# Layer-0 feed-forward: fp16 hi/lo split of the down projection, a pairwise sum of squares, and semaphore recycling moved into that phase

A Trainium2 kernel in raw Bass, reviewed for correctness before it was run.

## The reference

~~~python
import numpy as np
import jax
import jax.numpy as jnp
def _softmax(x, axis=-1):
    return jax.nn.softmax(x, axis=axis)
def _gelu(x):
    return jax.nn.gelu(x, approximate=True)
def _silu(x):
    return jax.nn.silu(x)
def _sigmoid(x):
    return jax.nn.sigmoid(x)
def _layernorm(x, axis=-1, eps=1e-05):
    m = jnp.mean(x, axis=axis, keepdims=True)
    v = jnp.var(x, axis=axis, keepdims=True)
    return (x - m) / jnp.sqrt(v + eps)
def _scatter_add(tgt, idx, src, axis=0):
    return tgt.at[idx].add(src)
def _segment_sum(src, seg, n):
    return jax.ops.segment_sum(src, seg, n)
kernel_name = 'mk_recurrent_d2_jaxref_r8_d6f01c'
def setup_inputs(seed: int=0):
    np.random.seed(seed)
    _w = jnp.asarray
    def _L0_attn_setup():
        import jax, jax.numpy as jnp
        import numpy as np
        DIM = 128
        DIM_HEAD = 128
        HEADS = 8
        DIM_INNER = DIM_HEAD * HEADS
        key = jax.random.key(seed)
        k_x, k_qkv, k_out = jax.random.split(key, 3)
        x = jax.random.normal(k_x, (2, 256, DIM), dtype=jnp.float32)
        gamma = jnp.ones((DIM,), dtype=jnp.float32)
        w_qkv = jax.random.uniform(k_qkv, (DIM_INNER * 3, DIM), dtype=jnp.float32, minval=-1.0, maxval=1.0) / np.sqrt(DIM)
        w_out = jax.random.uniform(k_out, (DIM, DIM_INNER), dtype=jnp.float32, minval=-1.0, maxval=1.0) / np.sqrt(DIM_INNER)
        return {'x': x, 'gamma': gamma, 'w_qkv': w_qkv, 'w_out': w_out}
    _L0_attn_in = _L0_attn_setup()
    def _L0_ffn_setup():
        import jax, jax.numpy as jnp
        import numpy as np
        EPS = 1e-08
        def _ternary_linear(x, w):
            alpha = jnp.mean(jnp.abs(w))
            w_t = jnp.sign(w) * (jnp.abs(w) > 0.5 * alpha).astype(w.dtype)
            w_q = w + jax.lax.stop_gradient(w_t - w)
            d = x.shape[-1]
            rms = jnp.sqrt(jnp.sum(x * x, axis=-1, keepdims=True)) / jnp.sqrt(jnp.asarray(d, x.dtype))
            x_norm = x / (rms + EPS)
            return jnp.einsum('bsd,fd->bsf', x_norm, w_q)
        key = jax.random.key(seed)
        k1, k2, k3 = jax.random.split(key, 3)
        d_model, d_ff = (128, 512)
        B, S = (4, 512)
        x = jax.random.normal(k1, (B, S, d_model), dtype=jnp.float32)
        w_up = jax.random.normal(k2, (d_ff, d_model), dtype=jnp.float32) * 0.02
        w_down = jax.random.normal(k3, (d_model, d_ff), dtype=jnp.float32) * 0.02
        return {'x': x, 'w_up': w_up, 'w_down': w_down}
    _L0_ffn_in = _L0_ffn_setup()
    def _L1_attn_setup():
        import jax, jax.numpy as jnp
        import numpy as np
        H = 16
        E = 128
        D = E // H
        M = 128
        EPS = 1e-12
        key = jax.random.key(seed)
        ks = jax.random.split(key, 12)
        s = 0.02
        B, S = (8, 128)
        return {'hidden_states': jax.random.normal(ks[0], (B, S, E), jnp.float32), 'Wq': jax.random.normal(ks[1], (E, E), jnp.float32) * s, 'bq': jnp.zeros((E,), jnp.float32), 'Wk': jax.random.normal(ks[2], (E, E), jnp.float32) * s, 'bk': jnp.zeros((E,), jnp.float32), 'Wv': jax.random.normal(ks[3], (E, E), jnp.float32) * s, 'bv': jnp.zeros((E,), jnp.float32), 'dist_emb': jax.random.normal(ks[4], (2 * M - 1, D), jnp.float32) * s, 'Wo': jax.random.normal(ks[5], (E, E), jnp.float32) * s, 'bo': jnp.zeros((E,), jnp.float32), 'ln_gamma': jnp.ones((E,), jnp.float32), 'ln_beta': jnp.zeros((E,), jnp.float32)}
    _L1_attn_in = _L1_attn_setup()
    def _L1_ffn_setup():
        import jax, jax.numpy as jnp
        import numpy as np
        B, S, D = (2, 256, 128)
        E, K, F = (16, 2, 64)
        FS = 128
        key = jax.random.key(seed)
        ks = jax.random.split(key, 8)
        def w(k, shape, fan_in):
            return jax.random.normal(k, shape, jnp.float32) / np.sqrt(fan_in).astype(np.float32)
        return {'x': jax.random.normal(ks[0], (B, S, D), jnp.float32), 'Wr': w(ks[1], (D, E), D), 'Wg': w(ks[2], (E, D, F), D), 'Wu': w(ks[3], (E, D, F), D), 'Wd': w(ks[4], (E, F, D), F), 'Sg': w(ks[5], (D, FS), D), 'Su': w(ks[6], (D, FS), D), 'Sd': w(ks[7], (FS, D), FS)}
    _L1_ffn_in = _L1_ffn_setup()
    _d = {'L0_attn_x': _L0_attn_in['x'], 'L0_attn_gamma': _L0_attn_in['gamma'], 'L0_attn_w_qkv': _L0_attn_in['w_qkv'], 'L0_attn_w_out': _L0_attn_in['w_out'], 'L0_ffn_w_up': _L0_ffn_in['w_up'], 'L0_ffn_w_down': _L0_ffn_in['w_down'], 'L1_attn_Wq': _L1_attn_in['Wq'], 'L1_attn_bq': _L1_attn_in['bq'], 'L1_attn_Wk': _L1_attn_in['Wk'], 'L1_attn_bk': _L1_attn_in['bk'], 'L1_attn_Wv': _L1_attn_in['Wv'], 'L1_attn_bv': _L1_attn_in['bv'], 'L1_attn_dist_emb': _L1_attn_in['dist_emb'], 'L1_attn_Wo': _L1_attn_in['Wo'], 'L1_attn_bo': _L1_attn_in['bo'], 'L1_attn_ln_gamma': _L1_attn_in['ln_gamma'], 'L1_attn_ln_beta': _L1_attn_in['ln_beta'], 'L1_ffn_Wr': _L1_ffn_in['Wr'], 'L1_ffn_Wg': _L1_ffn_in['Wg'], 'L1_ffn_Wu': _L1_ffn_in['Wu'], 'L1_ffn_Wd': _L1_ffn_in['Wd'], 'L1_ffn_Sg': _L1_ffn_in['Sg'], 'L1_ffn_Su': _L1_ffn_in['Su'], 'L1_ffn_Sd': _L1_ffn_in['Sd']}
    _x0 = _d['L0_attn_x']
    _d['L0_attn_x'] = jax.random.normal(jax.random.fold_in(jax.random.key(seed), 1), (8, 512, 128), dtype=_x0.dtype)
    del _x0
    return _d
def reference(L0_attn_x, L0_attn_gamma, L0_attn_w_qkv, L0_attn_w_out, L0_ffn_w_up, L0_ffn_w_down, L1_attn_Wq, L1_attn_bq, L1_attn_Wk, L1_attn_bk, L1_attn_Wv, L1_attn_bv, L1_attn_dist_emb, L1_attn_Wo, L1_attn_bo, L1_attn_ln_gamma, L1_attn_ln_beta, L1_ffn_Wr, L1_ffn_Wg, L1_ffn_Wu, L1_ffn_Wd, L1_ffn_Sg, L1_ffn_Su, L1_ffn_Sd):
    def _L0_attn_ref(x, gamma, w_qkv, w_out):
        import jax, jax.numpy as jnp
        import numpy as np
        DIM = 128
        DIM_HEAD = 128
        HEADS = 8
        DIM_INNER = DIM_HEAD * HEADS
        scale_norm = DIM ** 0.5
        scale_attn = DIM_HEAD ** (-0.5)
        l2 = jnp.sqrt(jnp.sum(x * x, axis=-1, keepdims=True))
        xn = x / jnp.maximum(l2, 1e-12) * scale_norm * gamma
        qkv = jnp.einsum('bnc,fc->bnf', xn, w_qkv)
        b, n, _ = qkv.shape
        qkv = qkv.reshape(b, n, 3, HEADS, DIM_HEAD)
        q, k, v = (qkv[:, :, 0], qkv[:, :, 1], qkv[:, :, 2])
        q = q * scale_attn
        sim = jnp.einsum('bihd,bjhd->bhij', q, k)
        causal_mask = jnp.triu(jnp.ones((n, n), dtype=bool), k=1)
        neg = -jnp.finfo(sim.dtype).max
        sim = jnp.where(causal_mask, neg, sim)
        attn = jax.nn.softmax(sim, axis=-1)
        out = jnp.einsum('bhij,bjhd->bihd', attn, v)
        out = out.reshape(b, n, DIM_INNER)
        return jnp.einsum('bnf,cf->bnc', out, w_out)
    def _L0_ffn_ref(x, w_up, w_down):
        import jax, jax.numpy as jnp
        import numpy as np
        EPS = 1e-08
        def _ternary_linear(x, w):
            alpha = jnp.mean(jnp.abs(w))
            w_t = jnp.sign(w) * (jnp.abs(w) > 0.5 * alpha).astype(w.dtype)
            w_q = w + jax.lax.stop_gradient(w_t - w)
            d = x.shape[-1]
            rms = jnp.sqrt(jnp.sum(x * x, axis=-1, keepdims=True)) / jnp.sqrt(jnp.asarray(d, x.dtype))
            x_norm = x / (rms + EPS)
            return jnp.einsum('bsd,fd->bsf', x_norm, w_q)
        h = jax.nn.gelu(_ternary_linear(x, w_up), approximate=False)
        return _ternary_linear(h, w_down)
    def _L1_attn_ref(hidden_states, Wq, bq, Wk, bk, Wv, bv, dist_emb, Wo, bo, ln_gamma, ln_beta):
        import jax, jax.numpy as jnp
        import numpy as np
        H = 16
        E = 128
        D = E // H
        M = 128
        EPS = 1e-12
        B, S, _ = hidden_states.shape
        def heads(x):
            return x.reshape(B, S, H, D).transpose(0, 2, 1, 3)
        q = heads(hidden_states @ Wq + bq)
        k = heads(hidden_states @ Wk + bk)
        v = heads(hidden_states @ Wv + bv)
        scores = jnp.einsum('bhqd,bhkd->bhqk', q, k)
        pos_l = jnp.arange(S)[:, None]
        pos_r = jnp.arange(S)[None, :]
        dist_idx = pos_l - pos_r + M - 1
        pos_emb = dist_emb[dist_idx]
        rel_q = jnp.einsum('bhld,lrd->bhlr', q, pos_emb)
        rel_k = jnp.einsum('bhrd,lrd->bhlr', k, pos_emb)
        scores = (scores + rel_q + rel_k) / jnp.sqrt(jnp.asarray(D, scores.dtype))
        probs = jax.nn.softmax(scores, axis=-1)
        ctx = jnp.einsum('bhqk,bhkd->bhqd', probs, v)
        ctx = ctx.transpose(0, 2, 1, 3).reshape(B, S, E)
        h = ctx @ Wo + bo + hidden_states
        mu = jnp.mean(h, axis=-1, keepdims=True)
        var = jnp.mean(jnp.square(h - mu), axis=-1, keepdims=True)
        out = (h - mu) * jax.lax.rsqrt(var + EPS) * ln_gamma + ln_beta
        return out
    def _L1_ffn_ref(x, Wr, Wg, Wu, Wd, Sg, Su, Sd):
        import jax, jax.numpy as jnp
        import numpy as np
        B, S, D = (2, 256, 128)
        E, K, F = (16, 2, 64)
        FS = 128
        b, s, d = x.shape
        T = b * s
        xf = x.reshape(T, d)
        shared = jax.nn.silu(xf @ Sg) * (xf @ Su) @ Sd
        probs = jax.nn.softmax(xf @ Wr, axis=-1)
        topk_p, topk_i = jax.lax.top_k(probs, K)
        n_exp = Wr.shape[1]
        cw = jnp.zeros((T, n_exp), x.dtype).at[jnp.arange(T)[:, None], topk_i].add(topk_p)
        def step(acc, ew):
            wg, wu, wd, c = ew
            y = jax.nn.silu(xf @ wg) * (xf @ wu) @ wd
            return (acc + y * c[:, None], None)
        routed, _ = jax.lax.scan(step, jnp.zeros_like(xf), (Wg, Wu, Wd, cw.T))
        return (routed + shared).reshape(b, s, d)
    x = L0_attn_x
    xn = _layernorm(x, axis=-1)
    s = _L0_attn_ref(xn, L0_attn_gamma, L0_attn_w_qkv, L0_attn_w_out)
    g = _silu(_L0_ffn_ref(xn, L0_ffn_w_up, L0_ffn_w_down))
    x = x + s * g
    xn = _layernorm(x, axis=-1)
    s = _L1_attn_ref(xn, L1_attn_Wq, L1_attn_bq, L1_attn_Wk, L1_attn_bk, L1_attn_Wv, L1_attn_bv, L1_attn_dist_emb, L1_attn_Wo, L1_attn_bo, L1_attn_ln_gamma, L1_attn_ln_beta)
    g = _silu(_L1_ffn_ref(xn, L1_ffn_Wr, L1_ffn_Wg, L1_ffn_Wu, L1_ffn_Wd, L1_ffn_Sg, L1_ffn_Su, L1_ffn_Sd))
    x = x + s * g
    return x
_drawn_inputs = setup_inputs
def setup_inputs(seed=0):
    import zlib
    import numpy as np
    out = dict(_drawn_inputs(seed))
    spreads = {'L0_attn_gamma': (1.0, 0.2),
     'L1_attn_bq': (0.0, 0.8),
     'L1_attn_bk': (0.0, 0.8),
     'L1_attn_bv': (0.0, 0.8),
     'L1_attn_bo': (0.0, 0.319),
     'L1_attn_ln_gamma': (1.0, 0.2),
     'L1_attn_ln_beta': (0.0, 0.292)}
    factors = {'L1_attn_Wq': 8.0,
     'L1_attn_Wk': 8.0,
     'L1_attn_Wv': 8.0,
     'L1_attn_dist_emb': 8.0,
     'L1_attn_Wo': 8.0}
    for name, (base, spread) in spreads.items():
        noise = np.random.default_rng([zlib.crc32(name.encode()), seed]).standard_normal(out[name].shape)
        drawn = base * np.exp(spread * noise) if base else spread * noise
        out[name] = jnp.asarray(drawn.astype(out[name].dtype))
    for name, factor in factors.items():
        out[name] = (out[name] * factor).astype(out[name].dtype)
    return out
~~~

## The kernel before

This version passed the check below.

Parts that the change does not touch are left out, as marked.

~~~python
from contextlib import ExitStack
import concourse.bass as bass
from concourse import mybir
F32 = mybir.dt.float32
F16 = mybir.dt.float16
BF16 = mybir.dt.bfloat16
ALU = mybir.AluOpType
ACT = mybir.ActivationFunctionType
AX = mybir.AxisListType
P = 128
BATCH, SEQ, DIM = 8, 512, 128
TOK = BATCH * SEQ
TILES = TOK // P
LT = SEQ // P
CH = 4
CT = TILES // CH
H0 = 8
FF = 512
FT = FF // P
H1, D1 = 16, 8
HG = 8
NHG = H1 // HG
DE = D1 + 1
DV = DE + D1
Q_STACK = (0, 0, 1, 1)
K_STACK = (0, 1, 0, 1)
M_REL = 128
NDIST = 2 * M_REL - 1
JG = 4
NA_ = SEQ // JG
TW = 2 * SEQ - JG
TOFF = SEQ - JG
NEXP, FE, PAIRS = 16, 64, 8
QK_SCALE = 64.0
SM0 = float(P) ** -0.5
SM1 = float(D1) ** -0.5
NEG = -1.0e30
def flat(ap):
    return ap.rearrange("p a b -> p (a b)")
def bc_last(col, n):
    return col.unsqueeze(2).to_broadcast([col.shape[0], col.shape[1], n])
def bc_mid(row, a):
    return row.unsqueeze(1).to_broadcast([row.shape[0], a, row.shape[1]])
def build(nc, ins, out):
    ctx = ExitStack()
    with ctx:
        def sb(name, shape, dt=F32, stack=ctx):
            return stack.enter_context(nc.sbuf_tensor(name, shape, dt))
        def pb(name, shape, dt=F32, stack=ctx):
            return stack.enter_context(nc.psum_tensor(name, shape, dt))
        live = []
        def sem(name):
            live.append(nc.alloc_semaphore(name=name))
            return live[-1]
        def renew_semaphores():
            nc.all_engine_barrier()
            nc.clear_and_free_semaphores(list(live))
            live.clear()
            nc.all_engine_barrier()
        def scratch(name, shape, dt):
            return nc.dram_tensor(name, shape, dt, kind="Internal").ap()
        X = sb("X", [P, TILES, DIM])
        S = sb("S", [P, TILES, DIM])
        ident = sb("ident", [P, P])
        ident_bf = sb("ident_bf", [P, P], BF16)
        ones_bf = sb("ones_bf", [P, P], BF16)
        q_d = scratch("q_stack", (H1, D1, 4, TOK), F16)
        k_d = scratch("k_stack", (H1, D1, 4, TOK), F16)
        qx_d = scratch("q_groups", (H1, D1, 4, BATCH, SEQ), F16)
        kx_d = scratch("k_groups", (H1, D1, 4, BATCH, SEQ), F16)
        xn_d = scratch("xn_keep", (TOK, DIM), F32)
        v_d = scratch("v_split", (TOK, H1 * DV), F16)
        rb_d = scratch("rel_bound", (TOK, H1), F32)
        ctx_d = scratch("context", (TOK, DIM), F32)
        layer0(nc, sb, pb, sem, ins, X, S, ident, ident_bf, ones_bf)
        renew_semaphores()
        layer1(nc, sb, pb, sem, ins, out, X, S, ident, ident_bf, ones_bf, (q_d, k_d, qx_d, kx_d, v_d, rb_d, ctx_d, xn_d))
def norm_stats(dve, nc, step, src, dst, sq, mean, var, c):
    t = slice(c * CT, (c + 1) * CT)
    step(nc.vector.tensor_reduce(mean[:, t], src[:, t, :], AX.X, ALU.add))
    step(nc.vector.tensor_scalar(mean[:, t], mean[:, t], 1.0 / DIM, None, ALU.mult))
    step(nc.vector.tensor_tensor(dst[:, t, :], src[:, t, :], bc_last(mean[:, t], DIM), ALU.subtract))
    step(nc.vector.tensor_tensor(sq[:, :, :], dst[:, t, :], dst[:, t, :], ALU.mult))
    step(nc.vector.tensor_reduce(var[:, t], sq[:, :, :], AX.X, ALU.add))
def wait_for(eng, s, value):
    if not isinstance(value, int) or value > 0:
        eng.wait_ge(s, value)
class Chain:
    def __init__(self, eng, s):
        self.eng, self.s, self.n = eng, s, 0
    def __call__(self, ins):
        self.n += 1
        ins.then_inc(self.s, 1)
        self.eng.wait_ge(self.s, self.n)
def layer0(nc, sb, pb, sem, ins, X, S, ident, ident_bf, ones_bf):
    with ExitStack() as st:
        ZH = sb("ZH", [P, TOK], F16, st)
        ZL = sb("ZL", [P, TOK], F16, st)
        UH = sb("UH", [P, TOK], F16, st)
        UL = sb("UL", [P, TOK], F16, st)
        MH = sb("MH", [P, H0, P], F16, st)
        ML = sb("ML", [P, H0, P], F16, st)
        NH = sb("NH", [P, H0, P], F16, st)
        NL = sb("NL", [P, H0, P], F16, st)
        cmask = sb("cmask", [P, 2, P], BF16, st)
        wupT = sb("wupT", [P, FF], F32, st)
        wdnT = sb("wdnT", [P, FT, P], F32, st)
        l0_prepare(nc, sb, pb, sem, ins, X, S, ident, ident_bf, ones_bf,
                   ZH, ZL, UH, UL, MH, ML, NH, NL, cmask, wupT, wdnT)
        l0_attention(nc, sb, pb, sem, S, ident_bf, ones_bf, ZH, ZL, MH, ML, NH, NL, cmask)
        l0_ffn(nc, sb, pb, sem, X, S, UH, UL, wupT, wdnT)
def l0_prepare(nc, sb, pb, sem, ins, X, S, ident, ident_bf, ones_bf,
               ZH, ZL, UH, UL, MH, ML, NH, NL, cmask, wupT, wdnT):
    with ExitStack() as st:
        XC = sb("XC", [P, TILES, DIM], F32, st)
        Z = sb("Z", [P, 2, CT, DIM], F32, st)
        U = sb("U", [P, 2, CT, DIM], F32, st)
        sq = sb("sq0", [P, CT, DIM], F32, st)
        mean = sb("mean0", [P, TILES], F32, st)
        var = sb("var0", [P, TILES], F32, st)
        rstd = sb("rstd0", [P, TILES], F32, st)
        l2 = sb("l2", [P, TILES], F32, st)
        za = sb("za", [P, TILES], F32, st)
        ub = sb("ub", [P, TILES], F32, st)
        gamma = sb("gamma", [P, DIM], F32, st)
        wqkv = sb("wqkv", [P, 3 * H0, P], F32, st)
        woT = sb("woT", [P, H0, P], F32, st)
        cmf = sb("cmf", [P, 2, P], F32, st)
        eps = sb("eps0", [P, 1], F32, st)
        tp = [pb(f"tp{i}", [P, 512], F32, st) for i in range(4)]
        wp = [pb(f"wp{i}", [P, 512], F32, st) for i in range(2)]
        x_in = [sem(f"x_in{c}") for c in range(CH)]
# ... lines 133 to 141 left out
        with nc.Block() as block:
            @block.sync
            def _(sp):
# ... lines 145 to 148 left out
                sp.dma_start(woT[:, :, :], ins["w_outT"].rearrange("(k d) c -> d k c", d=P)).then_inc(w_in, 16)
                sp.dma_start(wupT[:, :], ins["w_upT"]).then_inc(k_in, 16)
                sp.dma_start(wdnT[:, :, :], ins["w_downT"].rearrange("(k f) c -> f k c", f=P)).then_inc(k_in, 16)
            @block.gpsimd
            def _(pool):
                nc.gpsimd.memset(ones_bf[:, :], 1.0).then_inc(pool_ok, 1)
                nc.gpsimd.memset(S[:, :, :], 0.0).then_inc(s_zero, 1)
                pool.wait_ge(k_in, 16 * 4)
                nc.gpsimd.tensor_copy(ident_bf[:, :], ident[:, :]).then_inc(pool_ok, 1)
                nc.gpsimd.tensor_copy(cmask[:, :, :], cmf[:, :, :]).then_inc(pool_ok, 1)
            @block.vector
            def _(dve):
                step = Chain(dve, dve_step)
                nc.vector.memset(eps[:, :], 1e-5).then_inc(eps_ok, 1)
                for c in range(CH):
# ... lines 164 to 170 left out
                    step(nc.vector.tensor_tensor(sq[:, :, :], XC[:, t, :], XC[:, t, :], ALU.mult))
                    nc.vector.tensor_reduce(l2[:, t], sq[:, :, :], AX.X, ALU.add).then_inc(l2_in, 1)
                    dve.wait_ge(l2_ok, c + 1)
                    step(nc.vector.tensor_scalar(za[:, t], l2[:, t], 1e-12, DIM ** -0.5, ALU.max, ALU.mult))
# ... lines 175 to 186 left out
                    for i in range(4):
# ... lines 188 to 191 left out
                        nc.vector.tensor_tensor(lo[:, o:o + 512], tp[i][:, :], hi[:, o:o + 512],
                                                ALU.subtract).then_inc(tp_lo, 1)
                for n in range(4):
                    lo, hi = (ML, MH) if n < 2 else (NL, NH)
                    h = 4 * (n % 2)
                    dve.wait_ge(wp_hi, n + 1)
                    nc.vector.scalar_tensor_tensor(out=flat(lo[:, h:h + 4, :]), in0=wp[n % 2][:, :],
                                                   scalar=QK_SCALE, in1=flat(hi[:, h:h + 4, :]),
                                                   op0=ALU.mult, op1=ALU.subtract).then_inc(wp_lo, 1)
            @block.scalar
            def _(act):
                act.dma_start(ident[:, :], ins["identity"]).then_inc(k_in, 16)
                act.dma_start(cmf[:, :, :], ins["causal"].rearrange("k p c -> p k c")).then_inc(k_in, 16)
                act.dma_start(gamma[:, :], ins["gamma"].partition_broadcast(P)).then_inc(g_in, 16)
# ... lines 206 to 245 left out
def l0_attention(nc, sb, pb, sem, S, ident_bf, ones_bf, ZH, ZL, MH, ML, NH, NL, cmask):
    AUX = ((3,), (0, 2), (1,))
    AUX_OFF = {3: 0, 0: 0, 2: P, 1: 0}
    AUX_DONE = (1, 3, 4)
    KEYS = ((2, 3), (1,), (0,))
    NGRP = len(KEYS)
    BASE = {2: 0, 3: 2 * P, 1: 3 * P, 0: 6 * P}
    GRP = ((0, 3 * P), (3 * P, 6 * P), (6 * P, 10 * P))
    NB = 4
    with ExitStack() as st:
        qH = sb("qH", [P, 2, SEQ], F16, st)
        qL = sb("qL", [P, 2, SEQ], F16, st)
        VH = sb("V0H", [P, NB, LT, P + 1], F16, st)
        VL = sb("V0L", [P, NB, LT, P], F16, st)
        mx = sb("mx0", [P, 2, LT], F32, st)
        dmx = sb("dmx0", [P, 2, LT, P], BF16, st)
        PF = sb("PF0", [P, 2, 10 * P], F32, st)
        PH = sb("PH0", [P, 2, 10 * P], F16, st)
        PL = sb("PL0", [P, 2, 10 * P], F16, st)
        rz = sb("rz0", [P, LT], F32, st)
        Sb = sb("Sb", [P, LT, P], F32, st)
        QP = pb("QP", [P, 512], F32, st)
        VP = pb("VP0", [P, 512], F32, st)
        AX_ = [pb(f"AXP{i}", [P, 512], F32, st) for i in range(2)]
        ST = [pb(f"STP{i}", [P, 512], F32, st) for i in range(2)]
        OPB = [pb(f"OP{i}", [P, 512], F32, st) for i in range(2)]
        OP = [o[:, 0:2 * (P + 1)].rearrange("p (t c) -> p t c", t=2) for o in OPB]
        VPV = VP[:, :].rearrange("p (t c) -> p t c", t=LT)
# ... lines 274 to 286 left out
        with nc.Block() as block:
            @block.gpsimd
            def _(pool):
                nc.gpsimd.memset(VH[:, :, :, P:P + 1], 1.0).then_inc(ones_col, 1)
                def diagonal(b, h):
                    pool.wait_ge(aux_max, (count(b, h) + 1) * LT)
                    nc.gpsimd.tensor_tensor(dmx[:, h % 2, :, :], bc_mid(ident_bf[:, :], LT),
                                            bc_last(mx[:, h % 2, :], P), ALU.mult).then_inc(dmx_ready, 1)
                def low(b, h):
                    for k, (o0, o1) in enumerate(GRP):
                        pool.wait_ge(p_ready, count(b, h) * NGRP + k + 1)
                        nc.gpsimd.tensor_tensor(PL[:, h % 2, o0:o1], PF[:, h % 2, o0:o1], PH[:, h % 2, o0:o1],
                                                ALU.subtract).then_inc(p_low, 1)
                def keep(b):
                    pool.wait_ge(acc_step, (b + 1) * H0 * LT)
                    nc.gpsimd.tensor_copy(S[:, bass.ds(b * LT, LT), :], Sb[:, :, :]).then_inc(s_kept, 1)
                def batch(b):
                    for h in range(H0):
# ... lines 305 to 315 left out
            def _(act):
                def high(b, h):
                    act.wait_ge(q_ready, count(b, h) + 1)
                    nc.scalar.copy(qH[:, h % 2, :], QP[:, :]).then_inc(q_hi, 1)
                    act.wait_ge(v_ready, count(b, h) + 1)
                    wait_for(act, o_ready, (count(b, h) - NB + 1) * 2)
# ... lines 322 to 341 left out
            def _(dve):
                def low(b, h):
                    dve.wait_ge(q_hi, count(b, h) + 1)
                    nc.vector.tensor_tensor(qL[:, h % 2, :], QP[:, :], qH[:, h % 2, :], ALU.subtract).then_inc(q_lo, 1)
                    dve.wait_ge(v_hi, count(b, h) + 1)
                    nc.vector.tensor_tensor(VL[:, h % NB], VPV, VH[:, h % NB, :, 0:P], ALU.subtract).then_inc(v_lo, 1)
                def maxima(b, h):
                    wait_for(dve, dmx_ready, count(b, h) - 1)
# ... lines 350 to 388 left out
            def _(pe):
                pe.wait_ge(ones_col, 1)
                def z(half, b, o, n):
                    return half[:, bass.ds(b * SEQ + o, n)]
                def query(b, h):
# ... lines 394 to 441 left out
                            mm = nc.tensor.matmul(o, PL[:, h % 2, p], VH[:, h % NB, r, :], start=False, stop=(r == t))
                        if t % 2:
                            mm.then_inc(o_ready, 1)
                def batch(b):
                    for h in range(H0):
                        query(b, h)
                        project(b, h)
                        pe.wait_ge(q_hi, count(b, h) + 1)
                        aux(b, h, 0)
                        aux(b, h, 1)
                        if back(b, h, 2):
                            values(*back(b, h, 2))
                        aux(b, h, 2)
                        if back(b, h, 1):
                            scores(*back(b, h, 1))
                batch(0)
                with pe.Fori(1, BATCH) as b:
                    batch(b)
                values(BATCH - 1, H0 - 2)
                scores(BATCH - 1, H0 - 1)
                values(BATCH - 1, H0 - 1)
def l0_ffn(nc, sb, pb, sem, X, S, UH, UL, wupT, wdnT):
    with ExitStack() as st:
        tu = sb("tu", [P, FF], F16, st)
        td = sb("td", [P, FT, P], F32, st)
        ta = sb("ta", [P, FF], F32, st)
        tb = sb("tb", [P, FF], F32, st)
        ones_f = sb("ones_f", [P, P], F32, st)
        rs = sb("rs", [P, 2], F32, st)
        thr = sb("thr", [P, 2], F32, st)
        nthr = sb("nthr", [P, 2], F32, st)
        Hb = sb("Hb", [P, 2, FT, 512], F32, st)
        H2 = sb("H2", [P, 2, FT, 512], F32, st)
        Y = sb("Y", [P, TILES, P], F32, st)
        ss = sb("ss", [P, TILES], F32, st)
        rr = sb("rr", [P, TILES], F32, st)
        UP = [pb(f"UP{i}", [P, 512], F32, st) for i in range(3)]
        DP = [pb(f"DP{i}", [P, 512], F32, st) for i in range(2)]
        QP = [pb(f"QQ{i}", [P, 512], F32, st) for i in range(2)]
        TP = pb("TPs", [P, 512], F32, st)
        w_step, wsum_ok, tot_ok, tern_ok = sem("w_step"), sem("wsum_ok"), sem("tot_ok"), sem("tern_ok")
        onef_ok = sem("onef_ok")
        up_ok, gelu_ok, sq_ok = sem("up_ok"), sem("gelu_ok"), sem("sq_ok")
        dn_ok, y_ok = sem("dn_ok"), sem("y_ok")
        rms_in, rms_ok, pre_ok, silu_ok, res_step = (sem(n) for n in ("rms_in", "rms_ok", "pre_ok", "silu_ok", "res_step"))
        NCK = TOK // 512
        with nc.Block() as block:
            @block.gpsimd
            def _(pool):
                nc.gpsimd.memset(ones_f[:, :], 1.0).then_inc(onef_ok, 1)
            @block.tensor
            def _(pe):
                pe.wait_ge(onef_ok, 1)
                pe.wait_ge(wsum_ok, 2)
                nc.tensor.matmul(TP[:, 0:2], ones_f[:, :], rs[:, :], start=True, stop=True).then_inc(tot_ok, 1)
                pe.wait_ge(tern_ok, 2)
                def up(c):
                    for f in range(FT):
                        n = c * FT + f
                        if n >= 3:
                            pe.wait_ge(gelu_ok, n - 2)
                        nc.tensor.matmul(UP[n % 3][:, :], tu[:, f * P:(f + 1) * P], UH[:, c * 512:(c + 1) * 512],
                                         start=True, stop=False)
                        nc.tensor.matmul(UP[n % 3][:, :], tu[:, f * P:(f + 1) * P], UL[:, c * 512:(c + 1) * 512],
                                         start=False, stop=True).then_inc(up_ok, 1)
                def down(c):
                    pe.wait_ge(sq_ok, (c + 1) * FT)
                    if c >= 2:
                        pe.wait_ge(y_ok, 2 * (c - 1))
                    for k in range(4):
                        for f in range(FT):
                            nc.tensor.matmul(DP[c % 2][:, k * P:(k + 1) * P], Hb[:, c % 2, f, k * P:(k + 1) * P],
                                             td[:, f, :], start=(f == 0), stop=(f == FT - 1))
                    for k in range(4):
                        for f in range(FT):
                            mm = nc.tensor.matmul(QP[c % 2][:, k:k + 1], H2[:, c % 2, f, k * P:(k + 1) * P],
                                                  ones_f[:, 0:1], start=(f == 0), stop=(f == FT - 1))
                    mm.then_inc(dn_ok, 1)
                for c in range(NCK + 1):
                    if c < NCK:
                        up(c)
                    if c >= 1:
                        down(c - 1)
            @block.scalar
            def _(act):
                for c in range(NCK):
                    for f in range(FT):
                        n = c * FT + f
                        act.wait_ge(up_ok, n + 1)
                        if c >= 2:
                            act.wait_ge(dn_ok, c - 1)
                        nc.scalar.activation(Hb[:, c % 2, f, :], UP[n % 3][:, :], ACT.Gelu).then_inc(gelu_ok, 1)
                act.wait_ge(rms_in, 1)
                nc.scalar.activation(rr[:, :], ss[:, :], ACT.Sqrt).then_inc(rms_ok, 1)
                for c in range(CH):
                    t = slice(c * CT, (c + 1) * CT)
                    act.wait_ge(pre_ok, c + 1)
                    nc.scalar.activation(Y[:, t, :], Y[:, t, :], ACT.Silu).then_inc(silu_ok, 1)
            @block.vector
            def _(dve):
                step = Chain(dve, w_step)
                wd = wdnT[:, :, :].rearrange("p f c -> p (f c)")
                nc.vector.tensor_reduce(rs[:, 0:1], wupT[:, :], AX.X, ALU.add, apply_absolute_value=True).then_inc(wsum_ok, 1)
                nc.vector.tensor_reduce(rs[:, 1:2], wd, AX.X, ALU.add, apply_absolute_value=True).then_inc(wsum_ok, 1)
                dve.wait_ge(tot_ok, 1)
                step(nc.vector.tensor_scalar(thr[:, :], TP[:, 0:2], 0.5 / (FF * DIM), None, ALU.mult))
                step(nc.vector.tensor_scalar(nthr[:, :], thr[:, :], -1.0, None, ALU.mult))
                for k, (w, d) in enumerate(((wupT[:, :], tu[:, :]), (wd, td[:, :, :].rearrange("p f c -> p (f c)")))):
                    step(nc.vector.tensor_scalar(ta[:, :], w, thr[:, k:k + 1], None, ALU.is_gt))
                    step(nc.vector.tensor_scalar(tb[:, :], w, nthr[:, k:k + 1], None, ALU.is_lt))
                    nc.vector.tensor_tensor(d, ta[:, :], tb[:, :], ALU.subtract).then_inc(tern_ok, 1)
                    dve.wait_ge(tern_ok, k + 1)
                def keep(c):
                    dve.wait_ge(dn_ok, c + 1)
                    nc.vector.tensor_copy(Y[:, 4 * c:4 * c + 4, :], DP[c % 2][:, :].rearrange("p (t c) -> p t c", t=4))\
                        .then_inc(y_ok, 1)
                    nc.vector.tensor_copy(ss[:, 4 * c:4 * c + 4], QP[c % 2][:, 0:4]).then_inc(y_ok, 1)
                for c in range(NCK):
                    for f in range(FT):
                        dve.wait_ge(gelu_ok, c * FT + f + 1)
                        if c >= 2:
                            dve.wait_ge(dn_ok, c - 1)
                        nc.vector.tensor_tensor(H2[:, c % 2, f, :], Hb[:, c % 2, f, :], Hb[:, c % 2, f, :],
                                                ALU.mult).then_inc(sq_ok, 1)
                    if c >= 1:
                        keep(c - 1)
                keep(NCK - 1)
                dve.wait_ge(y_ok, 2 * NCK)
                nc.vector.tensor_scalar(ss[:, :], ss[:, :], 1.0 / FF, None, ALU.mult).then_inc(rms_in, 1)
                dve.wait_ge(rms_ok, 1)
                step(nc.vector.tensor_scalar(rr[:, :], rr[:, :], 1e-8, None, ALU.add))
                step(nc.vector.reciprocal(rr[:, :], rr[:, :]))
                for c in range(CH):
                    t = slice(c * CT, (c + 1) * CT)
                    nc.vector.tensor_tensor(Y[:, t, :], Y[:, t, :], bc_last(rr[:, t], P), ALU.mult).then_inc(pre_ok, 1)
                for c in range(CH):
                    t = slice(c * CT, (c + 1) * CT)
                    dve.wait_ge(silu_ok, c + 1)
                    step(nc.vector.tensor_tensor(Y[:, t, :], Y[:, t, :], S[:, t, :], ALU.mult))
                    step(nc.vector.tensor_tensor(X[:, t, :], X[:, t, :], Y[:, t, :], ALU.add))
def layer1(nc, sb, pb, sem, ins, out, X, S, ident, ident_bf, ones_bf, dram):
    with ExitStack() as st:
        XH = sb("XH", [P, TOK], F16, st)
        XL = sb("XL", [P, TOK], F16, st)
        toep = [sb(n, [P, TW], F16, st) for n in ("toep_fwd", "toep_bwd")]
        l1_prepare(nc, sb, pb, sem, ins, X, XH, XL, toep, ident, dram)
# ... lines 588 to 590 left out
def l1_prepare(nc, sb, pb, sem, ins, X, XH, XL, toep, ident, dram):
    q_d, k_d, qx_d, kx_d, v_d, rb_d, ctx_d, xn_d = dram
    with ExitStack() as st:
        XN = sb("XN", [P, TILES, DIM], F32, st)
# ... lines 595 to 620 left out
        PR = [pb(f"pr{i}", [P, 512], F32, st) for i in range(2)]
        VP = [pb(f"vp{i}", [P, 512], F32, st) for i in range(2)]
        RP = pb("rp", [P, 512], F32, st)
# ... lines 624 to 634 left out
        NCK = TOK // 512
        with nc.Block() as block:
# ... lines 637 to 674 left out
            @block.gpsimd
            def _(pool):
                nc.gpsimd.memset(vo[:, :, :, :, D1:DE], 1.0).then_inc(vones, 1)
                for n in range(2 * NCK):
                    pool.wait_ge(lo_ok, n + 1)
                    if n >= 4:
                        pool.wait_ge(hx_out[n % 4], 32 * (n // 4))
                    nc.gpsimd.tensor_copy(hx[:, n % 4].rearrange("p s (j a) -> p s j a", j=JG),
                                          hs[:, n % 4].rearrange("p s (a j) -> p s j a", j=JG)).then_inc(hx_ok, 1)
# ... lines 684 to 724 left out
            def _(dve):
                step = Chain(dve, step_s)
                nc.vector.memset(eps[:, :], 1e-5).then_inc(eps_ok, 1)
                dve.wait_ge(wh_ok, 1)
                nc.vector.tensor_tensor(wl[:, :, :], w3[:, :, :], wh[:, :, :], ALU.subtract).then_inc(wl_ok, 1)
                def x_low(n):
                    dve.wait_ge(xh_ok, n + 1)
                    nc.vector.tensor_tensor(XL[:, n * 512:(n + 1) * 512], TPp[n % 2][:, :],
                                            XH[:, n * 512:(n + 1) * 512], ALU.subtract).then_inc(xl_ok, 1)
                for c in range(CH):
                    t = slice(c * CT, (c + 1) * CT)
# ... lines 736 to 757 left out
                for c in range(NCK):
                    for k in range(2):
                        n = 2 * c + k
                        dve.wait_ge(hi_ok, n + 1)
                        nc.vector.tensor_tensor(hs[:, n % 4, 1, :], qf[:, n % 2, :], hs[:, n % 4, 0, :],
                                                ALU.subtract).then_inc(lo_ok, 1)
                        if k == 0:
                            dve.wait_ge(vp_ok, c + 1)
                            if c >= 2:
                                dve.wait_ge(vo_ok, c - 1)
                            nc.vector.tensor_tensor(vf[:, c % 2],
                                                    VP[c % 2][:, :].rearrange("p (t h e) -> p t h e", t=4, h=H1),
                                                    bv, ALU.add).then_inc(vf_ok, 1)
                    dve.wait_ge(vh_ok, c + 1)
                    nc.vector.tensor_tensor(vo[:, c % 2, :, :, DE:DV], vf[:, c % 2], vo[:, c % 2, :, :, 0:D1],
                                            ALU.subtract).then_inc(vo_ok, 1)
                    dve.wait_ge(rp_ok, c + 1)
                    nc.vector.tensor_copy(rb[:, 4 * c:4 * c + 4, :],
# ... lines 776 to 813 left out
def l1_attention(nc, sb, pb, sem, ins, S, toep, ident_bf, ones_bf, dram):
    fwd, bwd = toep
    q_d, k_d, qx_d, kx_d, v_d, rb_d, ctx_d, xn_d = dram
    KC, QC = 32, 64
    SLOTS = SEQ // KC
    UC = SLOTS // NHG
    LAG = 4
    QG = H1 // 4
    NA, NB, NP32 = 4, 2, 4
    assert SLOTS == NHG * LT * (P // QC)
    with ExitStack() as st:
# ... lines 825 to 834 left out
        PF = sb("PF", [P, NP32, HG, QC], F32, st)
        PH = sb("PH", [P, NHG, LT, HG, P], F16, st)
        PL = sb("PL", [P, NHG, LT, HG, P], F16, st)
# ... lines 838 to 850 left out
        A = [pb(f"A{i}", [P, 512], F32, st) for i in range(NA)]
        B = [pb(f"B{i}", [P, 512], F32, st) for i in range(NB)]
        O = [pb(f"O{i}", [P, 512], F32, st) for i in range(2)]
# ... lines 854 to 894 left out
        with nc.Block() as block:
# ... lines 896 to 931 left out
            @block.gpsimd
            def _(pool):
                nc.gpsimd.memset(kbd[:, :, :, :], 0.0).then_inc(bd_zero, 1)
                pool.dma_start(gmf[:, :], ins["group"]).then_inc(gm_in, 16)
                nc.gpsimd.tensor_copy(idh[:, :], ident_bf[:, :]).then_inc(idh_ok, 1)
                pool.wait_ge(gm_in, 16)
                nc.gpsimd.tensor_copy(gm[:, :], gmf[:, :]).then_inc(gm_ok, 1)
                pool.wait_ge(gm_ok, 1)
                def spread_q(b, t):
                    if t == 0:
                        pool.wait_ge(qc_in, (b + 1) * 16 * JG)
                    wait_for(pool, b_ready, slots(b, t - 1))
                    nc.gpsimd.tensor_tensor(*spread(qd[:, t % 2], qc[:, :, t * P // JG:(t + 1) * P // JG]), ALU.mult)\
                      .then_inc(qd_ok, 1)
                def step(b, t, i):
# ... lines 947 to 949 left out
                    if at:
                        b0, t0, j = at
                        if t0 < LT:
                            g, r, half = split(j)
                            o = slice(half * QC, (half + 1) * QC)
                            pool.wait_ge(p_ready, slots(b0, t0) + j + 1)
                            nc.gpsimd.tensor_tensor(PL[:, g, r, :, o], PF[:, j % NP32], PH[:, g, r, :, o],
                                                    ALU.subtract).then_inc(pl_ok, 1)
                def store(b):
                    pool.wait_ge(c_ready, units(b, LT))
                    pool.dma_start(ctx_d.rearrange("(b t p) n -> b p t n", p=P, t=LT)[b], cb[:, :, :]).then_inc(c_out, 16)
                def most(b):
                    for t in range(LT - 1):
# ... lines 963 to 974 left out
                store(BATCH - 1)
                pool.wait_ge(c_out, 16 * BATCH)
            @block.tensor
            def _(pe):
# ... lines 979 to 1078 left out
            def _(dve):
                NMX = LT + 2
                def low(b, t, i):
                    dve.wait_ge(s1_hi, slots(b, t) + i + 1)
                    o = slice(i * KC, (i + 1) * KC)
                    nc.vector.tensor_tensor(S1L[:, t % 2, :, o], A[i % NA][:, :].rearrange("p (h c) -> p h c", h=H1),
                                            S1H[:, t % 2, :, o], ALU.subtract).then_inc(s1_lo, 1)
                def quarter(b, t, q):
                    if q == 0:
# ... lines 1088 to 1090 left out
                def shift(b, t):
# ... lines 1092 to 1099 left out
                    nc.vector.scalar_tensor_tensor(out=mx[:, :], in0=mx[:, :], scalar=-1.0, in1=rbb[:, t, :],
                                                   op0=ALU.mult, op1=ALU.subtract).then_inc(mx_step, 1)
                    dve.wait_ge(mx_step, n + LT + 2)
                def diagonal(b, t, g):
# ... lines 1104 to 1106 left out
                def divide(b, t, g):
# ... lines 1108 to 1116 left out
                    dve.wait_ge(o_step, n * 3 + 2)
                    nc.vector.tensor_tensor(ol[:, :, :], o[:, :, 0:D1], ol[:, :, :], ALU.add).then_inc(o_step, 1)
                    dve.wait_ge(o_step, n * 3 + 3)
                    nc.vector.tensor_tensor(c, ol[:, :, :], bc_last(rz[:, :], D1), ALU.mult).then_inc(c_ready, 1)
# ... lines 1121 to 1158 left out
def l1_project(nc, sb, pb, sem, ins, S, ident, dram):
    ctx_d, xn_d = dram[6:8]
    with ExitStack() as st:
        XN = sb("XNb", [P, TILES, DIM], F32, st)
        C = sb("C", [P, TILES, DIM], F32, st)
# ... lines 1164 to 1172 left out
        PR = [pb(f"pc{i}", [P, 512], F32, st) for i in range(2)]
# ... lines 1174 to 1176 left out
        NCK = TOK // 512
        with nc.Block() as block:
# ... lines 1179 to 1221 left out
            def _(dve):
# ... lines 1223 to 1226 left out
                for n in range(NCK):
                    dve.wait_ge(pr_ok, n + 1)
                    t = slice(4 * n, 4 * n + 4)
                    nc.vector.tensor_tensor(S[:, t, :], PR[n % 2][:, :].rearrange("p (t c) -> p t c", t=4),
                                            XN[:, t, :], ALU.add).then_inc(h_ok, 1)
                dve.wait_ge(h_ok, NCK)
                for c in range(CH):
# ... lines 1234 to 1241 left out
def l1_experts(nc, sb, pb, sem, ins, out, X, XH, XL, S, ident):
    with ExitStack() as st:
# ... lines 1244 to 1251 left out
        L = sb("L", [P, TILES, NEXP + 6], F32, st)
# ... lines 1253 to 1262 left out
        Y = sb("Y1", [P, TILES, P], F32, st)
        G = [pb(f"G{i}", [P, 512], F32, st) for i in range(2)]
        U = [pb(f"U{i}", [P, 512], F32, st) for i in range(2)]
        W = [pb(f"W{i}", [P, 512], F32, st) for i in range(2)]
# ... lines 1267 to 1274 left out
        NCK, NP = TOK // 512, PAIRS + 1
        out_v = out.rearrange("b (t p) c -> p (b t) c", p=P)
        with nc.Block() as block:
# ... lines 1278 to 1293 left out
            @block.gpsimd
            def _(pool):
                nc.gpsimd.tensor_copy(idh[:, :], ident[:, :]).then_inc(idh_ok, 1)
                pool.wait_ge(w_in, 16 * 7)
                nc.gpsimd.tensor_copy(pk[:, :, :], pkf[:, :, :]).then_inc(pk_ok, 1)
            @block.tensor
            def _(pe):
# ... lines 1301 to 1333 left out
                def down(n):
                    c, p = n // NP, n % NP
                    pe.wait_ge(hl_ok, n + 1)
                    if p == 0 and c >= 2:
                        pe.wait_ge(y_ok, c - 1)
                    for k in range(4):
                        o = slice(k * P, (k + 1) * P)
                        for i, (a, w) in enumerate(((hh, wh), (hh, wl), (hl, wh))):
                            mm = nc.tensor.matmul(Dn[c % 2][:, o], a[:, n % 2, o], w[:, 2, p, :],
                                                  start=(p == 0 and k == 0 and i == 0),
                                                  stop=(p == NP - 1 and i == 2), skip_group_check=True)
                    mm.then_inc(dn_ok, 1)
                for n in range(NCK * NP + 2):
                    if n < NCK * NP:
# ... lines 1348 to 1351 left out
            def _(act):
# ... lines 1353 to 1362 left out
                for n in range(NCK * NP + 1):
# ... lines 1364 to 1368 left out
                    if n >= 1:
                        act.wait_ge(h2_ok, n)
                        if n >= 3:
                            act.wait_ge(dn_ok, n - 2)
                        nc.scalar.copy(hh[:, (n - 1) % 2, :], hb[:, (n - 1) % 2, :]).then_inc(hh_ok, 1)
                for c in range(CH):
# ... lines 1375 to 1378 left out
            def _(dve):
                step = Chain(dve, step_s)
                dve.wait_ge(wrh_ok, 1)
                nc.vector.tensor_tensor(wrl[:, :], wr[:, :], wrh[:, :], ALU.subtract).then_inc(wrl_ok, 1)
                step(nc.vector.memset(L[:, :, NEXP:NEXP + 6], -1.0))
                dve.wait_ge(wh_ok, 3)
                nc.vector.tensor_tensor(wl[:, :, :, :], wf[:, :, :, :], wh[:, :, :, :], ALU.subtract).then_inc(wl_ok, 1)
                dve.wait_ge(log_ok, 1)
                lv = L[:, :, 0:NEXP]
                lp = G[0][:, :].rearrange("p (t e) -> p t e", e=NEXP)
                step(nc.vector.tensor_reduce(lm[:, :], lp, AX.X, ALU.max))
                nc.vector.tensor_tensor(lv, lp, bc_last(lm[:, :], NEXP), ALU.subtract).then_inc(exp_in, 1)
                dve.wait_ge(exp_ok, 1)
                step(nc.vector.tensor_reduce(lm[:, :], lv, AX.X, ALU.add))
# ... lines 1393 to 1403 left out
                step(nc.vector.tensor_copy(cl[:, :, 0:NEXP], lv))
                nc.vector.tensor_tensor(cl[:, :, NEXP:2 * NEXP], lv, cl[:, :, 0:NEXP], ALU.subtract).then_inc(cw_ok, 1)
                for n in range(NCK * NP + 1):
                    c, p = n // NP, n % NP
                    if n < NCK * NP:
                        dve.wait_ge(silu_ok, n + 1)
                        if n >= 2:
                            dve.wait_ge(hl_ok, n - 1)
                        m = nc.vector.tensor_tensor(hb[:, n % 2, :], U[n % 2][:, :], sg[:, n % 2, :], ALU.mult)
                        if p < PAIRS:
# ... lines 1414 to 1416 left out
                    if n >= 1:
                        dve.wait_ge(hh_ok, n)
                        nc.vector.tensor_tensor(hl[:, (n - 1) % 2, :], hb[:, (n - 1) % 2, :], hh[:, (n - 1) % 2, :],
                                                ALU.subtract).then_inc(hl_ok, 1)
                    if p == 1 and 1 <= c < NCK:
                        keep2(nc, dve, dn_ok, y_ok, Y, Dn, c - 1, NP)
                keep2(nc, dve, dn_ok, y_ok, Y, Dn, NCK - 1, NP)
                for c in range(CH):
                    t = slice(c * CT, (c + 1) * CT)
                    dve.wait_ge(s_ok, c + 1)
                    step(nc.vector.tensor_tensor(Y[:, t, :], Y[:, t, :], S[:, t, :], ALU.mult))
                    nc.vector.tensor_tensor(Y[:, t, :], Y[:, t, :], X[:, t, :], ALU.add).then_inc(out_ok, 1)
def keep2(nc, dve, dn_ok, y_ok, Y, Dn, c, NP):
    dve.wait_ge(dn_ok, (c + 1) * NP)
    nc.vector.tensor_copy(Y[:, 4 * c:4 * c + 4, :], Dn[c % 2][:, :].rearrange("p (t c) -> p t c", t=4)).then_inc(y_ok, 1)
def kernel(**inputs):
# ... lines 1433 to 1471 left out
    for name, value in host.items():
        value = _np.ascontiguousarray(value)
        arrays[f"in_{name}"] = value
        ins[name] = nc.dram_tensor(f"in_{name}", value.shape, _mybir.dt.from_np(value.dtype),
                                   kind="ExternalInput").ap()
    out = nc.dram_tensor("out_x", (BATCH, SEQ, DIM), F32, kind="ExternalOutput").ap()
# ... lines 1478 to 1481 left out
~~~

## The change

The down projection of the ternary feed-forward leaves fp32 matmuls: the GELU output is kept as an fp16 high half `Hh` and an fp16 remainder `Hl`, and both are multiplied by ternary weights that fp16 holds exactly. The squares for the RMS are first added across the four feature tiles on the Vector engine, so one ones-matmul per token tile replaces four. The semaphores of the first two layer-0 phases are cleared and freed by the GpSimd engine inside the feed-forward block, which removes two all-engine barriers between the layers.

~~~diff
--- before.py
+++ after.py
@@ -51,13 +51,12 @@
         live = []
         def sem(name):
             live.append(nc.alloc_semaphore(name=name))
             return live[-1]
-        def renew_semaphores():
-            nc.all_engine_barrier()
-            nc.clear_and_free_semaphores(list(live))
+        def finished():
+            old = list(live)
             live.clear()
-            nc.all_engine_barrier()
+            return old
         def scratch(name, shape, dt):
             return nc.dram_tensor(name, shape, dt, kind="Internal").ap()
         X = sb("X", [P, TILES, DIM])
         S = sb("S", [P, TILES, DIM])
@@ -71,10 +70,9 @@
         xn_d = scratch("xn_keep", (TOK, DIM), F32)
         v_d = scratch("v_split", (TOK, H1 * DV), F16)
         rb_d = scratch("rel_bound", (TOK, H1), F32)
         ctx_d = scratch("context", (TOK, DIM), F32)
-        layer0(nc, sb, pb, sem, ins, X, S, ident, ident_bf, ones_bf)
-        renew_semaphores()
+        layer0(nc, sb, pb, sem, finished, ins, X, S, ident, ident_bf, ones_bf)
         layer1(nc, sb, pb, sem, ins, out, X, S, ident, ident_bf, ones_bf, (q_d, k_d, qx_d, kx_d, v_d, rb_d, ctx_d, xn_d))
 def norm_stats(dve, nc, step, src, dst, sq, mean, var, c):
     t = slice(c * CT, (c + 1) * CT)
     step(nc.vector.tensor_reduce(mean[:, t], src[:, t, :], AX.X, ALU.add))
@@ -91,9 +89,9 @@
     def __call__(self, ins):
         self.n += 1
         ins.then_inc(self.s, 1)
         self.eng.wait_ge(self.s, self.n)
-def layer0(nc, sb, pb, sem, ins, X, S, ident, ident_bf, ones_bf):
+def layer0(nc, sb, pb, sem, finished, ins, X, S, ident, ident_bf, ones_bf):
     with ExitStack() as st:
         ZH = sb("ZH", [P, TOK], F16, st)
         ZL = sb("ZL", [P, TOK], F16, st)
         UH = sb("UH", [P, TOK], F16, st)
@@ -107,9 +105,9 @@
         wdnT = sb("wdnT", [P, FT, P], F32, st)
         l0_prepare(nc, sb, pb, sem, ins, X, S, ident, ident_bf, ones_bf,
                    ZH, ZL, UH, UL, MH, ML, NH, NL, cmask, wupT, wdnT)
         l0_attention(nc, sb, pb, sem, S, ident_bf, ones_bf, ZH, ZL, MH, ML, NH, NL, cmask)
-        l0_ffn(nc, sb, pb, sem, X, S, UH, UL, wupT, wdnT)
+        l0_ffn(nc, sb, pb, sem, finished, X, S, UH, UL, wupT, wdnT)
 def l0_prepare(nc, sb, pb, sem, ins, X, S, ident, ident_bf, ones_bf,
                ZH, ZL, UH, UL, MH, ML, NH, NL, cmask, wupT, wdnT):
     with ExitStack() as st:
         XC = sb("XC", [P, TILES, DIM], F32, st)
@@ -459,19 +457,22 @@
                     batch(b)
                 values(BATCH - 1, H0 - 2)
                 scores(BATCH - 1, H0 - 1)
                 values(BATCH - 1, H0 - 1)
-def l0_ffn(nc, sb, pb, sem, X, S, UH, UL, wupT, wdnT):
+def l0_ffn(nc, sb, pb, sem, finished, X, S, UH, UL, wupT, wdnT):
+    old_semaphores = finished()
     with ExitStack() as st:
         tu = sb("tu", [P, FF], F16, st)
-        td = sb("td", [P, FT, P], F32, st)
+        td = sb("td", [P, FT, P], F16, st)
         ta = sb("ta", [P, FF], F32, st)
         tb = sb("tb", [P, FF], F32, st)
         ones_f = sb("ones_f", [P, P], F32, st)
         rs = sb("rs", [P, 2], F32, st)
         thr = sb("thr", [P, 2], F32, st)
         nthr = sb("nthr", [P, 2], F32, st)
         Hb = sb("Hb", [P, 2, FT, 512], F32, st)
+        Hh = sb("Hh", [P, 2, FT, 512], F16, st)
+        Hl = sb("Hl", [P, 2, FT, 512], F16, st)
         H2 = sb("H2", [P, 2, FT, 512], F32, st)
         Y = sb("Y", [P, TILES, P], F32, st)
         ss = sb("ss", [P, TILES], F32, st)
         rr = sb("rr", [P, TILES], F32, st)
@@ -480,16 +481,25 @@
         QP = [pb(f"QQ{i}", [P, 512], F32, st) for i in range(2)]
         TP = pb("TPs", [P, 512], F32, st)
         w_step, wsum_ok, tot_ok, tern_ok = sem("w_step"), sem("wsum_ok"), sem("tot_ok"), sem("tern_ok")
         onef_ok = sem("onef_ok")
-        up_ok, gelu_ok, sq_ok = sem("up_ok"), sem("gelu_ok"), sem("sq_ok")
+        up_ok, gelu_ok, sq_ok, hl_ok = sem("up_ok"), sem("gelu_ok"), sem("sq_ok"), sem("hl0_ok")
         dn_ok, y_ok = sem("dn_ok"), sem("y_ok")
         rms_in, rms_ok, pre_ok, silu_ok, res_step = (sem(n) for n in ("rms_in", "rms_ok", "pre_ok", "silu_ok", "res_step"))
         NCK = TOK // 512
         with nc.Block() as block:
             @block.gpsimd
             def _(pool):
                 nc.gpsimd.memset(ones_f[:, :], 1.0).then_inc(onef_ok, 1)
+                for c in range(NCK):
+                    for f in range(FT):
+                        n = c * FT + f
+                        pool.wait_ge(gelu_ok, n + 1)
+                        if c >= 2:
+                            pool.wait_ge(dn_ok, c - 1)
+                        nc.gpsimd.tensor_tensor(Hl[:, c % 2, f, :], Hb[:, c % 2, f, :], Hh[:, c % 2, f, :],
+                                                ALU.subtract).then_inc(hl_ok, 1)
+                nc.clear_and_free_semaphores(old_semaphores)
             @block.tensor
             def _(pe):
                 pe.wait_ge(onef_ok, 1)
                 pe.wait_ge(wsum_ok, 2)
@@ -504,19 +514,21 @@
                                          start=True, stop=False)
                         nc.tensor.matmul(UP[n % 3][:, :], tu[:, f * P:(f + 1) * P], UL[:, c * 512:(c + 1) * 512],
                                          start=False, stop=True).then_inc(up_ok, 1)
                 def down(c):
-                    pe.wait_ge(sq_ok, (c + 1) * FT)
+                    pe.wait_ge(hl_ok, (c + 1) * FT)
                     if c >= 2:
                         pe.wait_ge(y_ok, 2 * (c - 1))
                     for k in range(4):
                         for f in range(FT):
-                            nc.tensor.matmul(DP[c % 2][:, k * P:(k + 1) * P], Hb[:, c % 2, f, k * P:(k + 1) * P],
-                                             td[:, f, :], start=(f == 0), stop=(f == FT - 1))
+                            for half in (Hh, Hl):
+                                nc.tensor.matmul(DP[c % 2][:, k * P:(k + 1) * P], half[:, c % 2, f, k * P:(k + 1) * P],
+                                                 td[:, f, :], start=(f == 0 and half is Hh),
+                                                 stop=(f == FT - 1 and half is Hl))
+                    pe.wait_ge(sq_ok, (c + 1) * (2 * FT - 1))
                     for k in range(4):
-                        for f in range(FT):
-                            mm = nc.tensor.matmul(QP[c % 2][:, k:k + 1], H2[:, c % 2, f, k * P:(k + 1) * P],
-                                                  ones_f[:, 0:1], start=(f == 0), stop=(f == FT - 1))
+                        mm = nc.tensor.matmul(QP[c % 2][:, k:k + 1], H2[:, c % 2, 0, k * P:(k + 1) * P],
+                                              ones_f[:, 0:1], start=True, stop=True)
                     mm.then_inc(dn_ok, 1)
                 for c in range(NCK + 1):
                     if c < NCK:
                         up(c)
@@ -529,8 +541,11 @@
                         n = c * FT + f
                         act.wait_ge(up_ok, n + 1)
                         if c >= 2:
                             act.wait_ge(dn_ok, c - 1)
+                            act.wait_ge(hl_ok, (c - 1) * FT)
+                            act.wait_ge(sq_ok, (c - 1) * (2 * FT - 1))
+                        nc.scalar.activation(Hh[:, c % 2, f, :], UP[n % 3][:, :], ACT.Gelu)
                         nc.scalar.activation(Hb[:, c % 2, f, :], UP[n % 3][:, :], ACT.Gelu).then_inc(gelu_ok, 1)
                 act.wait_ge(rms_in, 1)
                 nc.scalar.activation(rr[:, :], ss[:, :], ACT.Sqrt).then_inc(rms_ok, 1)
                 for c in range(CH):
@@ -562,8 +577,13 @@
                         if c >= 2:
                             dve.wait_ge(dn_ok, c - 1)
                         nc.vector.tensor_tensor(H2[:, c % 2, f, :], Hb[:, c % 2, f, :], Hb[:, c % 2, f, :],
                                                 ALU.mult).then_inc(sq_ok, 1)
+                    base = c * (2 * FT - 1) + FT
+                    for k, (x, y) in enumerate(((0, 1), (2, 3), (0, 2))):
+                        dve.wait_ge(sq_ok, base if k < 2 else base + 2)
+                        nc.vector.tensor_tensor(H2[:, c % 2, x, :], H2[:, c % 2, x, :], H2[:, c % 2, y, :],
+                                                ALU.add).then_inc(sq_ok, 1)
                     if c >= 1:
                         keep(c - 1)
                 keep(NCK - 1)
                 dve.wait_ge(y_ok, 2 * NCK)
~~~

## The check

The check is the build for the chip, then a run in the instruction-level simulator with its race detector on. The run must end, and the outputs must be finite and agree with the reference within bounds. The ways it can end:

A. it passes
B. a data race: two accesses to the same memory (SBUF, PSUM or DRAM) that nothing orders, a PSUM bank conflict among them
C. a semaphore race: a wait that different increments can meet, or an increment or clear that is not ordered with a wait and can change what the wait sees
D. deadlock or hang: instructions wait on each other for ever, whether the build finds the cycle, the simulator stops, or the run times out
E. NaN or inf turns up in an output or on the way
F. wrong values: finite, but they differ from the reference by more than the check allows
G. a read of memory that was never written or still holds another tile's data, or an access out of bounds
H. the build refuses the kernel: no space, an operand or instruction that the hardware rules do not allow, or a check of the builder such as low-precision accumulation
I. the chip stops the program with an error

## The review, before the run

**Semaphore clear.** This deserves the least trust.
- `old_semaphores = finished()` runs before any `sem(...)` of `l0_ffn`, so the list holds only the semaphores of `l0_prepare` and `l0_attention`. None is waited on or raised in the feed-forward block.
- The clear must follow every old wait. `l0_attention` reads `NH` and `NL`, written by other engines in the previous block, with no semaphore passed between them. `l0_ffn` reuses the SBUF and PSUM of `l0_attention` in the same way. The passing version therefore already relied on a barrier at block exit, and that barrier orders the old waits before the clear.
- Layer 1 allocates the freed numbers but uses them only after the feed-forward block's exit, which Pool reaches after clearing.
- DMA increments: `k_in` gets 4 × 16 and Pool waits for 64 in `l0_prepare`. The other input semaphores feed work done there.
- The 16 feed-forward semaphores now stay live through layer 1. The semaphore budget and possible name clashes there cannot be seen. `hl0_ok` suggests that names were kept apart.

**`Hh` and `Hb`.** The `Hh` activation carries no increment; only the following `Hb` activation raises `gelu_ok`.
- ScalarE is strict FIFO (Trainium skill, PSUM page).
- The old code already counted back-to-back `gelu_ok` increments, which needs in-order completion. So `gelu_ok >= n+1` covers both writes and both reads of `UP[n % 3]`.
- PE reuses that bank after `gelu_ok >= n-2`, which covers chunk index n-3.

**Reuse of the double buffers, c >= 2.**
- ScalarE waits `dn_ok >= c-1`, `hl_ok >= (c-1)*FT` and `sq_ok >= (c-1)*(2*FT-1)`. PE, Pool and DVE are all done with chunk c-2 before `Hh` or `Hb` is overwritten.
- Pool waits `dn_ok >= c-1` before rewriting `Hl`, and DVE does the same before rewriting `H2`.
- PE reads `Hh` and `Hl` after `hl_ok >= (c+1)*FT`. `Hh` is covered transitively, because Pool waited on `gelu_ok` first.

**`sq_ok` counts.**
- Four squares and three adds give 7 per chunk, so `base = 7c+4`.
- Adds (0,1) and (2,3) wait for 7c+4. Add (0,2) waits for 7c+6, after both of them. The last add brings 7c+7, which is what PE waits for with `(c + 1) * (2 * FT - 1)`.
- At c = 7 the total is 56. Only DVE increments this semaphore, and only Pool increments `hl_ok`, which ends at 32.

**Deadlock.**
- PE runs up(c-1), down(c-2), up(c), down(c-1). ScalarE's chunk c needs down(c-2), which precedes up(c).
- down(c-1) needs keep(c-3), which DVE reaches in iteration c-2.
- keep(c-2) in DVE iteration c-1 needs only down(c-2). No cycle found.

**PSUM.**
- Eight full banks: 3 `UP`, 2 `DP`, 2 `QP`, 1 `TP`.
- Each `DP` column group starts at `f == 0 and half is Hh` and stops at `f == FT-1 and half is Hl`, finishing before the next group in that bank starts. `QP` groups are single matmuls.
- `y_ok >= 2*(c-1)` still protects both banks from the evacuation of chunk c-2.

**Space and dtypes.**
- `Hh` and `Hl` add 8 KiB each per partition, and `td` shrinks by 1 KiB. The phase stands near 150 KiB of about 208 KiB usable.
- Both matmul operands are fp16, as in `up`. Pool's fp32 minus fp16 into fp16 already appears in `l0_attention`'s `low`.
- No reduction writes a 16-bit output, and GpSimd touches no PSUM.

**Uninitialised reads.** Every `H2`, `Hh` and `Hl` slice is written before its reader's wait passes. PE now reads only `H2[:, c % 2, 0]`.

**Numerics.**
- Values -1, 0 and 1 are exact in fp16. The two halves keep about 22 bits, and a subnormal remainder costs about 3e-8 absolute.
- The pairwise sum is fp32. Against 4096 tokens, a shift near 1e-7 makes a top-2 flip in layer 1 very unlikely.

Chances: A 0.82, B 0.04, C 0.05, D 0.02, E 0.01, F 0.01, G 0.01, H 0.03, I 0.01.

Forecast: A.

## The result

The version passed the check.

## Which parts matter

Each of these was run through the same check:

- the change without its part at lines 508 to 518 (from `pe.wait_ge(sq_ok, (c + 1) * FT)`) of the kernel before: was refused by the build ("AssertionError: matmul: lhsT has dtype dt.float32 and rhs dt.float16; when either input is float32 or float32r both must have the same dtype (the compiler back end fails NEFF generation with NCC_IBIR034 "Mixing of 32-bit and non-32-bit Matmult inputs not supported"); tensor_copy one operand into a tile of the other's dtype /   line 109, in layer0: l0_ffn(nc, sb, pb, sem, finished, X, S, UH, UL, wupT, wdnT) /   line 502, in l0_ffn: @block.tensor")

## Why

The version passed the build, the run and the race detector. One run with a part left out is shown; the rest of the account is reasoning from the printed lines.

**Operand dtypes.** The change makes `td` fp16 and feeds `half[:, c % 2, f, k * P:(k + 1) * P]` from the fp16 tiles `Hh` and `Hl`. The run without the new `down` body kept fp32 `Hb` against fp16 `td`, and the build refused it: "lhsT has dtype dt.float32 and rhs dt.float16". The narrowing of `td` and the split therefore have to come together. That run stopped at the build, so it says nothing of the old `sq_ok` wait.

**Values of the split.** `Hl` is `Hb` minus `Hh`, so it makes up the rounding `Hh` received, up to its own rounding to fp16. Ternary weights are exact in fp16. The flags `start=(f == 0 and half is Hh)` and `stop=(f == FT - 1 and half is Hl)` make each column group one accumulation of eight matmuls. With `start=(f == 0)` alone, the `Hl` matmul at f = 0 would have begun the group again and, on a chip, dropped the first high product, giving wrong values (not run).

**The in-place sum.** Each chunk raises `sq_ok` seven times: four squares and three adds. `base = c * (2 * FT - 1) + FT` is 7c + 4. The first two adds wait for 7c + 4, and the add of tiles 0 and 2 waits for 7c + 6. PE waits for 7(c + 1), which is after the last add. The old threshold of 4(c + 1) would already be met at c = 0 by the fourth square, so PE could read `H2` tile 0 while DVE still added into it (not run).

**`Hh` without an increment.** Pool's read of `Hh` is ordered by its wait on `gelu_ok`, raised by the `Hb` activation that follows `Hh` on the same engine. PE waits on `hl_ok`, which Pool raises after that wait. This rests on in-order completion on ScalarE, which the check accepted.

**Buffer reuse.** Before writing `Hh` and `Hb` from chunk 2 on, ScalarE waits `act.wait_ge(dn_ok, c - 1)`. PE raises that count only after its own `hl_ok` and `sq_ok` waits for chunk c - 2. Pool and DVE have therefore finished with those slots too, and ScalarE's two extra waits follow from the first by counting. Whether the detector would accept the code without them is not run.

**The clear.** `finished()` is called before the feed-forward semaphores are allocated, so the list holds only those of the two earlier phases. Called later, it would have included semaphores still in use (not run).

Pool clears after its last `gelu_ok` wait. ScalarE raised that count after `up_ok` from PE, and PE waited for `tern_ok` from DVE. All three engines are thus in the new block, with their old waits behind them in program order. The sync engine has no code in the feed-forward block, so for it the order comes from the earlier blocks: as far as the printed lines show, its last load in `l0_prepare` raises `k_in`, which Pool waits for there, and any other sync code rests on the ends of those blocks. The end of this block must likewise put the clear before layer 1 reuses the numbers. No printed page states a barrier there; the pass shows only that the detector found the order sufficient.

**Not settled.** The evidence does not show how close the result came to its bounds, or how many semaphores remain once the 16 feed-forward ones stay live through layer 1. Speed was not measured.

## On a chip

The Trainium skill's PSUM page calls the ScalarE queue strict FIFO, but nothing shown measures that the `Hh` write has landed when the following `Hb` activation raises `gelu_ok`. How the chip's PE treats very small fp16 remainders in `Hl` is likewise not shown, and neither is the chip's behaviour when semaphores are cleared inside a running block.

## The review in hindsight

The forecast was right. The steps that decided it were the count of seven `sq_ok` increments per chunk against thresholds 7c + 4, 7c + 6 and 7(c + 1), and the observation that `gelu_ok` covers `Hh` because it comes from the next activation on the same engine. The remark that both matmul operands are fp16 also touches the one thing a run confirmed: the old body with the new `td` is refused.

There are three small points. For the order of the old waits, the review leaned on "a barrier at block exit", which it inferred from the passing version. The printed chain `gelu_ok` from `up_ok` from `tern_ok` already orders ScalarE, PE and DVE, and Pool's wait on `k_in` covers the sync engine's last load in `l0_prepare`, which leaves chiefly the start of layer 1 to the block end. It listed ScalarE's three reuse waits side by side without noting that `dn_ok` already implies the other two. It also wrote "chunk index n-3" where n counts feature tiles.

## What to carry to other kernels

When one matmul operand is narrowed, check the dtype of the other operand of every matmul that reads it; the build refuses a 32-bit operand beside a 16-bit one. When extra steps are added under an existing semaphore, recount the increments per trip and every threshold on it, including the engine's own waits between in-place steps. When a semaphore clear moves into a running phase, list which semaphores it holds, then find for each engine what puts its old waits and increments, those of its DMAs included, before the clear and the next use of those semaphores after it.
